# Two message-passing graph layers with segment sums and node normalisation

A Trainium2 kernel in raw Bass, and a series of changes to it. Each change is traced through the code, then its result is given.

Edges are handled in 391 groups of 512: the pool engine gathers source rows into an eight-slot ring `edge`, and the sync engine loads edge features. Layer 0 runs in steps of two groups: the tensor engine transposes and applies a two-stage MLP, the scalar engine does ReLU and copies, and the vector engine builds one-hot rows and the messages' low parts. `sum_messages` multiplies messages by the one-hots in `hot` into `ps_s`, and `accumulate` adds the result into a moving window of `acc`. Finished node chunks are staged, turned into node rows in `ps_nodes` or `ps_early` and normalised while later groups still run; layer 1 repeats this with a simpler message. Counting semaphores, for most kinds of work one per layer, order the engines.

## The inputs

The reference program's inputs, by name, type and shape:

~~~text
x: float32 [12500, 48]
src: int32 [200000]
dst: int32 [200000]
edge_attr_32: float32 [200000, 32]
edge_attr_48: float32 [200000, 48]
L0_gnn_W1: float32 [128, 128]
L0_gnn_b1: float32 [128]
L0_gnn_W2: float32 [128, 48]
L0_gnn_b2: float32 [48]
L1_gnn_eps: float32 [1]
~~~

## The kernel

This version passes the check below. Parts that the changes do not touch are left out, as marked.

~~~python
import math
from contextlib import ExitStack
import concourse.bass as bass
from concourse import mybir
F32 = mybir.dt.float32
F32R = mybir.dt.float32r
I32 = mybir.dt.int32
U32 = mybir.dt.uint32
ALU = mybir.AluOpType
ACT = mybir.ActivationFunctionType
AX = mybir.AxisListType
N = 12500
D = 48
DE = 32
H = 128
E = 200000
P = 128
TILES = 4
GE = P * TILES
UNROLL = 4
WIN = 48
GROUPS = -(-E // GE)
ITERS = -(-GROUPS // UNROLL)
LAST = GROUPS - 1 - (ITERS - 1) * UNROLL
SLOTS = ITERS * UNROLL
EPAD = SLOTS * GE
HALVES = SLOTS // 2
CHUNKS = 10
CN = N // CHUNKS
CB = 10
NP = CN // CB
PAIRS = SLOTS // 2
PARTS = 2
RING = 8
TALL = P // 2
SUMS = 2 * D + 1
MSGW = 100
HB = CB // 2
PIECES = 2 * CHUNKS
EARLY = CHUNKS - 1
NORM_ITER = ITERS - 1 - 2 * EARLY
ACCW = P * ITERS
XROWS = N + 1
TROWS = -(-(XROWS + P) // P) * P
NORM_EPS = 1e-5
PLACED = 3
BANKS = 4
SPLIT_X = 8
FIRST_PICK, LAST_PICK = SPLIT_X + PIECES // 4 + 1, 2 * ITERS - 3
SPLIT_X1 = LAST_PICK
LAST_HALVES = ((EARLY - 1, 1), (EARLY, 1))
ROUND = 1.5 * 2 ** 23
FIRST = 4
LISTED, SPLITS = 3, 4
SRC_AT = PIECES * HB * D - SLOTS * TILES
def plan(rates, last_group):
    picks, units, done, begun = [], {}, 0, None
    for s, rate in rates:
        units[s] = []
        for n in range(math.ceil(done), math.ceil(done + rate)):
            at, end = s + (n - done) / rate, s + (n + 1 - done) / rate
            if n % CHUNKS == 0:
                begun = at
            units[s].append((n // CHUNKS, n % CHUNKS))
            if n % CHUNKS == CHUNKS - 1:
                select = math.ceil(end - 0.38)
                picks.append((select + 1, math.floor(begun - 1.9), select))
        done += rate
    kept = [p for p in picks if p[0] <= last_group]
    return kept, {s: [(q, c) for q, c in u if q < len(kept)] for s, u in units.items()}
def thirds_of(products):
    n = len(products)
    return [n * k // 3 - 1 for k in (1, 2, 3)] if n >= 3 else []
def plan_pairs(first, last):
    picks, units = [], {}
# ... lines 76 to 84 left out
AHEAD = 2
PLAN0, PRODUCTS0 = plan_pairs(FIRST_PICK, LAST_PICK)
PICK0_OF = {group: q for q, (group, _, _) in enumerate(PLAN0)}
PLAN, PRODUCTS = plan([(s, 10 if s < 0 else 8 if s < UNROLL * NORM_ITER else 7) for s in range(-AHEAD, GROUPS)], GROUPS - 1)
PICK_OF = {group: q for q, (group, _, _) in enumerate(PLAN)}
THIRDS0 = {u[k] for u in PRODUCTS0.values() for k in thirds_of(u)}
THIRDS = {u[k] for s, u in PRODUCTS.items() if s >= 0 for k in thirds_of(u)}
# ... lines 92 to 95 left out
def build(nc, x, xT, src_tiles, dst_tiles, dst_groups, e32, e48, w1, w2, b1, b2, eps, ident, iota, center, normed,
          src_rows, src_columns, places, earlier, spare, out):
    ctx = ExitStack()
    with ctx:
        def sb(name, shape, dt=F32):
            return ctx.enter_context(nc.sbuf_tensor(name, shape, dt))
        def pb(name, shape, dt=F32):
            return ctx.enter_context(nc.psum_tensor(name, shape, dt))
        def sem(name):
            return ctx.enter_context(nc.semaphore(name))
        def sems(name, n):
            return [sem(f"{name}{k}") for k in range(n)]
        rows_dram = nc.dram_tensor("rows_dram", (SLOTS, P), F32, kind="Internal").ap()
        x1_dram = nc.dram_tensor("x1_dram", (N, D), F32, kind="Internal").ap()
        table = [nc.dram_tensor(f"table{n}_dram", (TROWS, D), F32, kind="Internal").ap() for n in range(2)]
# ... lines 111 to 172 left out
        spare_sb = sb("spare_sb", [P, 1])
        same = picked[:, :, :].rearrange("p f k -> p (f k)")[:, 0:P]
        same_earlier = picked[:, :, :].rearrange("p f k -> p (f k)")[:, P:2 * P]
        n_earlier = staged_sb[:, P + D:P + D + 1]
        to_spare = staged_sb[:, P + D + 1:P + D + 2]
# ... lines 178 to 180 left out
        ps_h = [pb(f"ps_h{k}", [H, GE]) for k in range(2)]
        ps_as = pb("ps_as", [P, H + 2 * WIN])
        ps_a = [ps_as[0:WIN, 0:H], ps_as[TALL:TALL + WIN, 0:H]]
        ps_s = [ps_as[0:SUMS, H + k * WIN:H + (k + 1) * WIN] for k in range(2)]
        ps_out = pb("ps_out", [P, 2 * TILES * D + CHUNKS])
        ps_m = ps_out[:, 0:2 * TILES * D].rearrange("p (g t f) -> p g t f", g=2, t=TILES)
        ps_iota = ps_out[:, 0:WIN]
        ps_places = ps_out[0:NP, 2 * TILES * D:]
        ps_nodes = pb("ps_nodes", [P, GE])
        ps_early = pb("ps_early", [P, CB * D])[:, :]
        ps_picked = [ps[:, 0:CB * D] for ps in (*ps_h, *ps_t)]
        ps_rows = ps_nodes[0:SLOTS // SPLITS, 0:SPLITS * P]
        ps_row, ps_merged = ps_t[1][:, 0:P], ps_h[1][:, 0:D]
        s_dst_g = sem("s_dst_g")
        s_dst_t = sem("s_dst_t")
        s_ident = sem("s_ident")
        s_normed = sem("s_normed")
        s_const = sem("s_const")
        s_set = sem("s_set")
# ... lines 200 to 206 left out
        s_general = sem("s_general")
        s_passed = sem("s_passed")
        s_xT = sem("s_xT")
        s_x = sem("s_x")
# ... lines 211 to 222 left out
        N_CONST = 17
        def layer_sems(n):
            per_slot = {"edges": 2 if n else RING // 2, "rows": RING, "row": PLACED, **({} if n else {"window": UNROLL})}
            counts = ("onehot", "awin", "stat", "trans", "edgeT", "pre", "h", "msgp", "sum", "high", "msg", "seg", "acc",
                      "parts", "zeroed", "places", "third", "ten", "picked", "staged", "nodes",
                      "resid", "square", "var", "std", "rstd", "norm")
            return {**{w: sems(f"s{n}_{w}", k) for w, k in per_slot.items()}, **{w: sem(f"s{n}_{w}") for w in counts}}
        def general_sems(n):
            counts = ("zeroed", "table", "idx", "edges", "dst", "rows", "trans", "edgeT", "pre", "h", "msgp", "sum",
                      "msg", "row", "same", "merged", "addend", "added", "step")
            return {w: sem(f"g{n}_{w}") for w in counts}
        S0, S1 = layer_sems(0), layer_sems(1)
        G0, G1 = general_sems(0), general_sems(1)
        block = ctx.enter_context(nc.Block())
        def wait_group(eng, s, i, u, back=0):
            if UNROLL * i + u - back < 0:
                return
            eng.wait_ge(s, i * UNROLL + (u - back + 1))
        def wait_count(eng, s, h, per, n):
            if isinstance(h, int) and per * h + n <= 0:
                return
            eng.wait_ge(s, h * per + n)
        def peeled(eng, body, count):
            body(0)
            with eng.Fori(1, count) as i:
                body(i)
        def chunk_of(i):
            late = i - NORM_ITER
            return divmod(late, 2) if 0 <= late < 2 * EARLY else None
        def layer(body, tail):
            for g in range(GROUPS + tail):
                i, u = divmod(g, UNROLL)
                body(i, u, chunk_of(i), chunk_of(i - 1))
        def layer_by_pairs(body):
            for p in range(HALVES + 3):
                body(p)
        def pair(p):
            return [g for g in (2 * p, 2 * p + 1) if p >= 0 and g < GROUPS]
        def wait_for(eng, s, g):
            if g >= 0:
                eng.wait_ge(s, g + 1)
        def piece_at(p, back):
            if p - back == 2 * ITERS - 5:
                return EARLY - 1, 1
            late = (p - back) // 2 - NORM_ITER
            return divmod(late, 2) if (p - back) % 2 == 0 and 0 <= late < 2 * EARLY - 1 else None
        def is_group(i, u):
            return 0 <= i * UNROLL + u < GROUPS
        def number(piece, after=0):
            return piece[0] * 2 + (piece[1] + after)
        def gathered(S, g):
            return TILES - 1 if g in (PICK_OF if S is S1 else PICK0_OF) else TILES
        def landed(S, g):
            return 16 * sum(gathered(S, k) for k in range(g % RING, g + 1, RING))
        def turns(q):
            return q // PLACED + 1
        def groups_of(i):
            return range(LAST + 1 if last_iteration(i) else UNROLL)
        def first_iteration(i):
            return isinstance(i, int) and i == 0
        def last_iteration(i):
            return isinstance(i, int) and i == ITERS - 1
# ... lines 285 to 299 left out
        def one(t, piece):
            return t[:, bass.ds(number(piece), 1)]
        def nodes_in_psum(piece):
            bank = ps_early if piece in LAST_HALVES else ps_nodes
            return bank[0:NP, 0:HB * D].unsqueeze(1)
        def chunks_of(nodes):
            return nodes.rearrange("p (c h) n -> p c (h n)", h=2)
        def by_chunk(sums):
            return sums[:, 0:N].rearrange("d (c n) -> d c n", c=CHUNKS)
        def by_node(dram):
            return dram.rearrange("(c p k) f -> p c (k f)", c=CHUNKS, p=NP)
        def store_chunk(sp, n, c):
            S, dram, nodes, done = ((S0, x1_dram, feats, s_x1), (S1, out, resid, s_out))[n]
            sp.wait_ge(S["norm"], number((c, 1), 1))
            sp.dma_start(by_node(dram)[:, bass.ds(c, 1)], chunks_of(nodes)[:, bass.ds(c, 1)]).then_inc(done, 16)
        @block.sync
        def _(sp):
            def load_e32(done, half, slot):
                sp.dma_start(edge[:, slot:slot + 2, :, 2 * D:P].rearrange("p g t f -> p (g t) f"),
                             e32[bass.ds(half, 1), :, :].rearrange("a p (t f) -> (a p) t f", f=DE)).then_inc(done, 16)
            def load_e48(done, half, slot):
                sp.dma_start(e48_sb[:, slot:slot + 2, :, :].rearrange("p g t f -> p (g t f)"),
                             e48[bass.ds(half, 1), :, :].rearrange("a p n -> (a p) n")).then_inc(done, 16)
# ... lines 323 to 327 left out
            def load_row(S, q, group):
                if q >= PLACED:
                    sp.wait_ge(S["places"], q - PLACED + 1)
                sp.dma_start(place_row[:, q % PLACED, :], rows_dram[group:group + 1, :].to_broadcast([NP, P])).then_inc(S["row"][q % PLACED], 16)
            def load_rows(steps):
                for q, (group, find, _) in enumerate(PLAN):
                    if find in steps:
                        load_row(S1, q, group)
            starts = []
            def loads0(p):
# ... lines 338 to 340 left out
                if p == 2 * LISTED + 6:
                    sp.wait_ge(s_rows, 1)
                    sp.dma_start(rows_dram.rearrange("(k p) e -> p k e", k=SPLITS), rows_sb.rearrange("p (k e) -> p k e", k=SPLITS)
                                 ).then_inc(s_rows_dram, 16)
                    sp.wait_ge(s_rows_dram, 16)
                for q, (group, find, _) in enumerate(PLAN0):
                    if find == p:
                        load_row(S0, q, group)
                wait_for(sp, S0["trans"], 2 * p - RING + 1)
                load_e32(S0["edges"][p % (RING // 2)], p, 2 * p % RING)
                wait_for(sp, S0["awin"], p - 2)
                for g in pair(p):
                    sp.dma_start(x_win[0:D, g % UNROLL, 0:WIN], xT[:, bass.ds(starts[g % UNROLL], WIN)]).then_inc(S0["window"][g % UNROLL], 16)
                if p in (4, 6):
                    for k in range(CHUNKS // 2 * (p // 2 - 2), CHUNKS // 2 * (p // 2 - 1)):
# ... lines 356 to 359 left out
            def loads1(i, c):
                if first_iteration(i):
                    sp.wait_ge(S0["pre"], GROUPS)
                for h in range(2):
                    wait_group(sp, S1["sum"], i, 2 * h + 1, back=UNROLL)
                    load_e48(S1["edges"][h], i * 2 + h, 2 * h)
                    if not first_iteration(i):
# ... lines 367 to 373 left out
            def loads_and_stores():
                for i in range(1, ITERS):
                    stored = i - NORM_ITER - 3
                    loads1(i, stored // 2 if stored >= 0 and stored % 2 == 0 else None)
# ... lines 378 to 396 left out
                def loads(h):
                    wait_count(sp, G["added"], h, 32 * TILES, 0)
                    sp.dma_start(idx[:, 0:2, :].rearrange("p g t -> p (g t)"),
                                 src_tiles[:, bass.ds(h * 2 * TILES, 2 * TILES)]).then_inc(G["idx"], 16)
                    (load_e48 if n else load_e32)(G["edges"], h, 0)
# ... lines 402 to 423 left out
        def _(pool):
            def gather(cols, rows_of, index, done):
                pool.indirect_dma_start(out=cols, out_offset=None, in_=rows_of,
                                        in_offset=bass.IndirectOffsetOnAxis(ap=index, axis=0)).then_inc(done, 16)
            def src_of(i, u, t):
                return src_all[:, (i * UNROLL + u) * TILES + t:(i * UNROLL + u) * TILES + t + 1]
            def thirds_before(products, step):
                return sum(len(thirds_of(u)) for s, u in products.items() if 0 <= s < step)
            def in_step(g, k):
                p = g // 2 - 2
                if k == 0:
                    wait_for(pool, S0["awin"], p)
                elif k == 1:
                    wait_for(pool, S0["msgp"], 2 * p - 4)
                elif k < 4:
                    wait_for(pool, S0["pre"], 2 * p - 4 + k)
                elif k < 7 and p >= 0 and thirds_of(PRODUCTS0.get(p, ())):
                    pool.wait_ge(S0["third"], thirds_before(PRODUCTS0, p) + k - 3)
            def in_thirds(g, t):
                step = g - 4
                if step >= 0 and t < 3 and thirds_of(PRODUCTS.get(step, ())):
                    pool.wait_ge(S1["third"], thirds_before(PRODUCTS, step) + t + 1)
            def gathers(S, rows_of, read, i):
                for u in groups_of(i):
                    g = i * UNROLL + u
                    if S is S1:
                        wait_for(pool, S[read], g - RING)
                    for t in range(gathered(S, g)):
                        if S is S0:
                            in_step(g, g % 2 * TILES + t)
                        else:
                            in_thirds(g, t)
                        gather(edge[:, g % RING, t, D:2 * D], rows_of, src_of(i, u, t), S["rows"][g % RING])
            pool.wait_ge(s_first_src, 16)
            gathers(S0, x, "trans", 0)
            def windowed():
                def others(S, rows_of, read):
                    for i in range(1, ITERS):
                        if S is S0 and i == FIRST:
                            pool.wait_ge(s_src, 16)
                        gathers(S, rows_of, read, i)
                others(S0, x, "trans")
                pool.wait_ge(s_x1, 16 * CHUNKS)
                gathers(S1, x1_dram, "sum", 0)
                others(S1, x1_dram, "sum")
            def general_layer(G, n):
                def steps(h):
                    for u in range(2):
                        pool.wait_ge(G["idx"], h * 16 + 16)
                        wait_count(pool, G["dst"], h, 2, u + 1)
                        pool.sem_inc(s_passed, 1)
                        for t in range(TILES):
                            gather(edge[:, u, t, D:2 * D], x1_dram if n else x, idx[:, u, t:t + 1], G["rows"])
                            if n == 0:
                                gather(edge[:, u, t, 0:D], x, dst_idx[:, t:t + 1], G["rows"])
                        for t in range(TILES):
                            wait_count(pool, G["addend"], h, 2 * TILES, u * TILES + t + 1)
                            pool.sem_inc(s_passed, 1)
                            pool.indirect_dma_start(out=table[n], in_=addend[:, :], in_offset=None, compute_op=ALU.add,
                                                    out_offset=bass.IndirectOffsetOnAxis(ap=target[:, :], axis=0),
                                                    ).then_inc(G["added"], 16)
                pool.wait_ge(G["table"], 16)
                peeled(pool, steps, HALVES)
            def general():
                for u in range(UNROLL):
                    pool.wait_ge(S0["rows"][u], 16 * TILES)
                general_layer(G0, 0)
                pool.wait_ge(s_x1, 16 * CHUNKS)
                general_layer(G1, 1)
            by_width(pool, general, windowed)
        @block.scalar
        def _(act):
            act.dma_start(ident_sb[:, :], ident).then_inc(s_ident, 16)
            act.dma_start(normed_sb[:, :], normed).then_inc(s_normed, 16)
            for dst, src in ((iota_sb[:, :], iota), (w2_sb[:, :], w2), (b1_sb[:, :], b1),
                             (places_sb[:, :], places), (b2_sb[:, :], b2.to_broadcast([P, D])), (res_scale[:, :], eps.to_broadcast([P, 1])),
                             *((c[k * D:(k + 1) * D, :], center) for c in (center0, center1) for k in range(2)), (w_full[:, :], w1), (earlier_sb[:, :], earlier),
                             (spare_sb[:, :], spare)):
                act.dma_start(dst, src).then_inc(s_const, 16)
            for u in range(UNROLL):
                act.dma_start(w_edge[D:P, u, :], w1[D:P, :]).then_inc(s_const, 16)
            act.wait_ge(s_const, 16 * N_CONST)
            def squares(S, slot, centred):
                nc.scalar.activation(square[:, slot:slot + 1, :], centred, ACT.Square).then_inc(S["square"], 1)
            def deviations(S, c):
                act.wait_ge(S["var"], number(c, 1))
                nc.scalar.activation(one(std, c), one(var, c), ACT.Sqrt, bias=norm_eps[0:NP, :], scale=1.0 / D).then_inc(S["std"], 1)
            def squares_of_sums(n, S, c):
                act.wait_ge(S["resid" if n else "nodes"], number(c, 1))
                squares(S, c[1], one(resid, c) if n else nodes_in_psum(c))
            def stage(S, i, c):
                act.wait_ge(S["acc"], i * UNROLL)
                nc.scalar.activation(staged[:, :].unsqueeze(1), by_chunk(acc[0:SUMS, :])[:, bass.ds(c, 1), :], ACT.Copy).then_inc(S["staged"], 1)
            def steps0(p):
                for g in pair(p):
                    wait_for(act, S0["trans"], g)
                    nc.scalar.activation(edgeT[:, g % UNROLL, :], ps_t[g % 2][:, :], ACT.Copy).then_inc(S0["edgeT"], 1)
                for g in pair(p - 2):
                    wait_for(act, S0["msgp"], pair(p - 2)[-1])
                    nc.scalar.activation(msg[:, g % UNROLL, :, 0:D], ps_m[:, g % 2, :, :], ACT.Copy).then_inc(S0["high"], 1)
                if piece_at(p, 5) is not None:
                    deviations(S0, piece_at(p, 5))
                for g in pair(p - 1):
                    wait_for(act, S0["pre"], g)
                    nc.scalar.activation(hT[:, g % 2, :], ps_h[g % 2][:, :], ACT.Relu, bias=b1_sb[:, :]).then_inc(S0["h"], 1)
                for g in pair(p - 1):
                    nc.scalar.activation(hot[:, g % UNROLL, :, :], edge[:, g % RING, :, 0:WIN], ACT.Copy)
                c = piece_at(p, 3)
                if c is not None and c[1] == 0:
                    stage(S0, (p - 3) // 2, c[0])
                if piece_at(p, 4) is not None:
                    squares_of_sums(0, S0, piece_at(p, 4))
                if p == 2 * LISTED + 3:
                    act.wait_ge(s_turned, 1)
                    nc.scalar.activation(rows_sb, ps_rows, ACT.Copy).then_inc(s_rows, 1)
            def steps1(i, u, c, before):
                if before is not None and u == 1:
                    squares_of_sums(1, S1, before)
                if is_group(i, u):
                    wait_group(act, S1["sum"], i, u)
                    nc.scalar.activation(msg[:, u, :, 0:D], pre1[:, u, :, :], ACT.Relu).then_inc(S1["high"], 1)
                if c is not None and c[1] == 0 and u == 2:
                    stage(S1, i, c[0])
                if before is not None and u == 2:
                    deviations(S1, before)
            def windowed():
                for n, S in ((0, S0), (1, S1)):
                    if n == 0:
                        layer_by_pairs(steps0)
                        act.wait_ge(S0["msg"], GROUPS)
                        nc.scalar.activation(ps_iota, iota_sb[:, :], ACT.Copy).then_inc(s_iota, 1)
                    else:
                        layer(steps1, 0)
                    for h in range(2):
                        squares_of_sums(n, S, (EARLY, h))
                    for h in range(2):
                        deviations(S, (EARLY, h))
            def norm(S):
                for m in range(PIECES + 1):
                    if m < PIECES:
                        if m >= 2:
                            act.wait_ge(S["var"], m - 1)
                        act.wait_ge(S["resid"], m + 1)
                        squares(S, m % 2, one(resid, divmod(m, 2)))
                    if m >= 1:
                        deviations(S, divmod(m - 1, 2))
            def general_steps0(h):
                for u in range(2):
                    wait_count(act, G0["trans"], h, 2, u + 1)
                    nc.scalar.activation(edgeT[:, 0, :], ps_t[0][:, :], ACT.Copy).then_inc(G0["edgeT"], 1)
                    wait_count(act, G0["pre"], h, 2, u + 1)
                    nc.scalar.activation(hT[:, 0, :], ps_h[0][:, :], ACT.Relu, bias=b1_sb[:, :]).then_inc(G0["h"], 1)
            def general_steps1(h):
                for u in range(2):
                    wait_count(act, G1["sum"], h, 2, u + 1)
                    nc.scalar.activation(pre1[:, 1, :, :], pre1[:, 0, :, :], ACT.Relu).then_inc(G1["msg"], 1)
            def general():
                peeled(act, general_steps0, HALVES)
                norm(S0)
                peeled(act, general_steps1, HALVES)
                norm(S1)
            act.wait_ge(s_set, 1)
            nc.scalar.activation(root_eps[:, :], norm_eps[:, :], ACT.Sqrt).then_inc(s_table, 1)
            act.wait_ge(s_table, 1)
            by_width(act, general, windowed)
        @block.tensor
        def _(pe):
# ... lines 591 to 598 left out
            def sum_messages(S, g):
# ... lines 600 to 602 left out
                for t in range(TILES):
                    last = nc.tensor.matmul(ps_s[g % 2], lhsT=msg[:, g % UNROLL, t, 0:SUMS], rhs=hot[:, g % UNROLL, t, :],
                                            start=(t == 0), stop=(t == TILES - 1))
                last.then_inc(S["seg"], 1)
            def output_layer(g):
                wait_for(pe, S0["h"], g)
                for t in range(TILES):
                    last = nc.tensor.matmul(ps_m[:, g % 2, t, :], lhsT=hT[:, g % 2, t * P:(t + 1) * P], rhs=w2_sb[:, :],
                                            start=True, stop=True)
                last.then_inc(S0["msgp"], 1)
# ... lines 613 to 618 left out
            def transposes(g):
                pe.wait_ge(S0["rows"][g % RING], landed(S0, g))
                for t in range(TILES):
                    if t == 1:
# ... lines 623 to 625 left out
            def edges_there(p):
                pe.wait_ge(S0["edges"][p % (RING // 2)], 16 * (p // (RING // 2)) + 16)
            def steps0(p):
                if pair(p):
                    if p < 3:
                        edges_there(p)
                    if not PRODUCTS0.get(p - 1):
                        wait_for(pe, S0["onehot"], pair(p)[-1])
                    wait_for(pe, S0["edgeT"], 2 * p - 1)
                    for g in pair(p):
                        transposes(g)
                    wait_for(pe, *((S0["stat"], 2 * p - 1) if p < 4 else (S0["acc"], 2 * p - 7)))
                    first = 2 * p % UNROLL
                    nc.tensor.matmul(ps_as[:, 0:H], lhsT=x_win[:, first:first + 2, :].rearrange("d g n -> d (g n)"), rhs=w_full[:, :],
# ... lines 640 to 658 left out
                if products:
                    wait_for(pe, S0["onehot"], pair(p + 1)[-1])
                pick_rows(S0, products[-1:], [ps_early])
                if p == 2 * LISTED + 2:
                    turn_places()
                c = piece_at(p, 4)
                if c is not None:
                    pe.wait_ge(S0["staged"], c[0] + 1)
                    if c == (EARLY - 1, 1):
                        pe.wait_ge(S0["picked"], 2 * len(PLAN0))
                    elif c != (0, 0):
                        pe.wait_ge(S0["norm"], number(c))
                    to_nodes(S0, staged, c)
            def steps1(i, u, c, before):
                if u % 2 == 0:
                    for back in (2, 1):
                        if is_group(i, u - back):
                            sum_messages(S1, i * UNROLL + u - back)
                if before is not None and u == 0:
                    pe.wait_ge(S1["staged"], before[0] + 1)
                    to_nodes(S1, staged, before)
                pick_rows(S1, PRODUCTS.get(i * UNROLL + u, ()), ps_picked)
            def pick_rows(S, products, banks):
                for q, c in products:
                    if c == 0:
                        if S is S0 and q > 0:
                            pe.wait_ge(S["picked"], 2 * q - 1)
                        pe.wait_ge(S["places"], q + 1)
                    for part in range(PARTS):
# ... lines 688 to 700 left out
            def last_to_nodes(S):
                pe.wait_ge(S["acc"], GROUPS)
                for h in range(2):
                    pe.wait_ge(S["resid" if S is S1 else "norm"], 2 * EARLY - 1 + h)
                    to_nodes(S, acc[0:SUMS, EARLY * CN:N], (EARLY, h))
            def windowed():
# ... lines 707 to 737 left out
            def general_steps1(h):
                for u in range(2):
                    merge_tiles(G1, h, u)
            def general():
                pe.wait_ge(s_known, 2)
                peeled(pe, general_steps0, HALVES)
                peeled(pe, general_steps1, HALVES)
            by_width(pe, general, windowed)
        @block.vector
        def _(dve):
            def linked(s):
                count = [0]
                def link(ins):
                    count[0] += 1
                    ins.then_inc(s, 1)
                    dve.wait_ge(s, count[0])
# ... lines 754 to 773 left out
            link(nc.vector.tensor_tensor(high[:, :], high[:, :], base[:, :], ALU.subtract))
            nc.vector.scalar_tensor_tensor(wide[:, :], high[:, :], float(WIN), late[:, :], ALU.is_ge, ALU.max).then_inc(s_wide, 1)
            dve.wait_ge(s_windows, 1)
            nc.vector.tensor_copy(base_row[:, :], ps_t[0][0:1, 0:SLOTS]).then_inc(s_known, 1)
# ... lines 778 to 789 left out
            def list_places(step):
                places = col_place[:, 0:SLOTS]
                src_col = src_all.rearrange("p (g t) -> p g t", t=TILES)[:, :, TILES - 1]
                if step == 0:
                    dve.wait_ge(s_first_src, 16)
                    dve.wait_ge(s_src, 16)
                    link(nc.vector.tensor_scalar(places, src_col, 1.0 / CB, 0.5 / CB - 0.5, ALU.mult, ALU.add))
                elif step == 1:
                    link(nc.vector.tensor_scalar(places, places, ROUND, None, ALU.add))
                elif step == 2:
                    link(nc.vector.tensor_scalar(col_rest[:, :], places, -ROUND, -float(CB), ALU.add, ALU.mult))
                else:
                    nc.vector.tensor_tensor(col_rest[:, :], col_rest[:, :], src_col, ALU.add).then_inc(s_listed, 1)
            def onehots(g, rows, numbers):
                return nc.vector.tensor_tensor(rows, numbers.unsqueeze(1).to_broadcast([P, TILES, WIN]),
                                               rel[:, g:g + 1, :].rearrange("p g t -> p (g t)").unsqueeze(2)
                                               .to_broadcast([P, TILES, WIN]), ALU.is_equal)
            starts, held = [], []
            def accumulate(S, g):
                if g % UNROLL == 0:
                    starts[:] = first_nodes(dve, held, S["acc"].name, g // UNROLL)
                first = starts[g % UNROLL]
                if S is S1 or g % 2 == 1:
                    wait_for(dve, S["acc"], g - 1)
                if S is S1 and g % 2 == 0:
                    wait_for(dve, S["seg"], min(g + 1, GROUPS - 1))
                nc.vector.tensor_tensor(acc[0:SUMS, bass.ds(first, WIN)], acc[0:SUMS, bass.ds(first, WIN)], ps_s[g % 2], ALU.add).then_inc(S["acc"], 1)
            def low_part(S, g):
                slot = g % UNROLL
                high = msg[:, slot, :, 0:D].bitcast(F32)
                if S is S0:
                    nc.vector.tensor_tensor(msg[:, slot, :, D:2 * D], ps_m[:, g % 2, :, :], high, ALU.subtract).then_inc(S["msg"], 1)
                else:
                    nc.vector.scalar_tensor_tensor(msg[:, slot, :, D:2 * D], pre1[:, slot, :, :], 0.0, high, ALU.max, ALU.subtract).then_inc(S["msg"], 1)
            def offset_messages(p):
                if pair(p):
                    wait_for(dve, S0["high"], pair(p)[-1])
                for q, (_, find, _) in enumerate(PLAN0):
                    if find == p + 2:
                        find_places(S0, q)
                for g in pair(p):
                    low_part(S0, g)
            def place_windows(p):
                if not pair(p - 3):
                    wait_for(dve, S0["awin"], p)
                for g in pair(p):
                    nc.vector.tensor_copy(w_edge[0:WIN, g % UNROLL, :], ps_a[g % 2]).then_inc(S0["stat"], 1)
            def zero_sums(read, c, pieces=1):
                dve.wait_ge(read, c * pieces + pieces)
                nc.vector.tensor_copy(by_chunk(acc[0:SUMS, :])[:, bass.ds(c, 1), :], zeros[0:SUMS, :].unsqueeze(1).to_broadcast([SUMS, 1, CN])).then_inc(S0["zeroed"], 1)
            def steps0(p):
# ... lines 841 to 843 left out
                if p == 3:
                    dve.wait_ge(s_xT, 16 * CHUNKS)
                if pair(p - 3):
                    wait_for(dve, S0["seg"], pair(p - 3)[-1])
                if pair(p):
                    place_windows(p)
                for g in pair(p - 3):
                    accumulate(S0, g)
                if 2 * LISTED <= p < 2 * LISTED + 2:
                    for step in range(2):
                        list_places(2 * (p - 2 * LISTED) + step)
                for g in pair(p + 1):
                    onehots(g, edge[:, g % RING, :, 0:WIN], iota_sb[:, :]).then_inc(S0["onehot"], 1)
                if p == 0:
                    nc.vector.memset(acc[0:SUMS, 0:N], 0.0).then_inc(s_set, 1)
                if piece_at(p, 6) is not None:
                    divide(S0, piece_at(p, 6), in_psum(piece_at(p, 6)), feats)
                offset_messages(p - 2)
                if SPLIT_X <= p < SPLIT_X + PIECES // 4:
                    dve.wait_ge(s_rows_x, 16 * CHUNKS)
                    for m in range(4 * (p - SPLIT_X), 4 * (p - SPLIT_X) + 4):
                        split(divmod(m, 2), 0)
                c = piece_at(p, 4)
                if c is not None and c[1] == 1:
                    zero_sums(S0["staged"], c[0])
                if piece_at(p, 5) is not None:
                    sum_squares(S0, piece_at(p, 5))
                for m in range(2 * EARLY):
                    if p == (2 * ITERS + 1 if m == 2 * EARLY - 1 else max(SPLIT_X1 + m // 5, 2 * (NORM_ITER + m) + 6)):
                        split(divmod(m, 2), PIECES)
            def find_places(S, q):
                dve.wait_ge(S["row"][q % PLACED], 16 * turns(q))
                nc.vector.tensor_tensor(at_place[:, q % PLACED, :, :], place_row[:, q % PLACED, :].unsqueeze(1).to_broadcast([NP, CHUNKS, P]),
                                        ps_places.unsqueeze(2).to_broadcast([NP, CHUNKS, P]), ALU.is_equal).then_inc(S["places"], 1)
            def select_rows(S, picks, q, banks):
                group = picks[q][0]
                dve.wait_ge(S["ten"], q + 1)
                nc.vector.scalar_tensor_tensor(picked[:, :, :].rearrange("p f k -> p k f"),
                                               iota_sb[:, 0:CB].unsqueeze(2).to_broadcast([P, CB, D]),
                                               col_rest[:, group:group + 1], banks[q % len(banks)].rearrange("p (k f) -> p k f", f=D),
                                               ALU.is_equal, ALU.mult).then_inc(S["picked"], 1)
                dve.wait_ge(S["picked"], 2 * q + 1)
                nc.vector.tensor_reduce(edge[:, group % RING, TILES - 1, D:2 * D], picked[:, :, :], AX.X, ALU.add).then_inc(S["picked"], 1)
            def picks_of_step(step):
                for q, (_, _, select) in enumerate(PLAN):
                    if select == step:
                        select_rows(S1, PLAN, q, ps_picked)
                for q, (_, find, _) in enumerate(PLAN):
                    if find == step:
                        find_places(S1, q)
            def steps1(i, u, c, before):
                if is_group(i, u):
                    if i * UNROLL + u in PICK_OF:
                        dve.wait_ge(S1["picked"], 2 * PICK_OF[i * UNROLL + u] + 2)
                    if u % 2 == 0:
                        dve.wait_ge(S1["edges"][u // 2], i * 16 + 16)
                    g = i * UNROLL + u
                    dve.wait_ge(S1["rows"][g % RING], landed(S1, g))
                    nc.vector.tensor_tensor(pre1[:, u, :, :], edge[:, g % RING, :, D:2 * D], e48_sb[:, u, :, :], ALU.add).then_inc(S1["sum"], 1)
                if is_group(i, u + 1):
                    onehots(g + 1, hot[:, (u + 1) % UNROLL, :, :], ps_iota)
                if u % 2 == 0:
                    for back in (2, 1):
                        if is_group(i, u - back):
                            accumulate(S1, i * UNROLL + u - back)
                if is_group(i, u):
                    wait_for(dve, S1["high"], g)
                    low_part(S1, g)
                picks_of_step(i * UNROLL + u)
                if before is not None and u == 0:
                    add_residual(S1, before)
                if before is not None and u == 2:
                    sum_squares(S1, before)
                if before is not None and u == 3:
                    divide(S1, before, in_resid(before), resid)
            def as_nodes(t):
                return t.rearrange("p c (k f) -> p (c k) f", f=D)
            def flat(t):
                return t.rearrange("p c k -> p (c k)")
            def over_features(t):
                return flat(t).unsqueeze(2).to_broadcast([NP, HB, D])
            def add_residual(S, c):
                dve.wait_ge(S["nodes"], number(c, 1))
                nc.vector.scalar_tensor_tensor(one(resid, c), one(feats, c), res_scale[0:NP, :], nodes_in_psum(c),
                                               ALU.mult, ALU.add).then_inc(S["resid"], 1)
            def sum_squares(S, c):
                dve.wait_ge(S["square"], number(c, 1))
                nc.vector.tensor_reduce(flat(one(var, c)), as_nodes(square[:, c[1]:c[1] + 1, :]), AX.X, ALU.add).then_inc(S["var"], 1)
            def divide(S, c, centred, nodes):
                dve.wait_ge(S["std"], number(c, 1))
                nc.vector.reciprocal(one(rstd, c), one(std, c)).then_inc(S["rstd"], 1)
                dve.wait_ge(S["rstd"], number(c, 1))
                nc.vector.tensor_tensor(as_nodes(one(nodes, c)), centred, over_features(one(rstd, c)), ALU.mult).then_inc(S["norm"], 1)
            def in_psum(c):
                return as_nodes(nodes_in_psum(c))
            def in_resid(c):
                return as_nodes(one(resid, c))
# ... lines 941 to 943 left out
                if done_before:
                    dve.wait_ge(S0["norm"], number(c, 1))
                nc.vector.tensor_scalar(part[0], x1, 0.0, None, ALU.add).then_inc(done, 1)
                dve.wait_ge(done, (done_before + number(c)) * PARTS + 1)
                nc.vector.tensor_tensor(part[1], x1, part[0].bitcast(F32), ALU.subtract).then_inc(done, 1)
            def windowed():
                for g in pair(0):
                    onehots(g, edge[:, g % RING, :, 0:WIN], iota_sb[:, :]).then_inc(S0["onehot"], 1)
                layer_by_pairs(steps0)
                dve.wait_ge(s_iota, 1)
                onehots(0, hot[:, 0, :, :], ps_iota)
                for h in range(2):
                    sum_squares(S0, (EARLY, h))
                for h in range(2):
                    divide(S0, (EARLY, h), in_psum((EARLY, h)), feats)
                picks_of_step(-4)
                for h in range(2):
                    split((EARLY, h), PIECES)
                picks_of_step(-3)
                picks_of_step(-2)
                zero_sums(S0["nodes"], EARLY, 2)
                picks_of_step(-1)
                dve.wait_ge(S0["zeroed"], CHUNKS)
                layer(steps1, 2)
                for h in range(2):
                    add_residual(S1, (EARLY, h))
                for h in range(2):
                    sum_squares(S1, (EARLY, h))
                for h in range(2):
                    divide(S1, (EARLY, h), in_resid((EARLY, h)), resid)
            def general_layer(G, S, n, link):
                per_half = [0]
                def steps(h):
                    count = [0]
                    def step(ins):
                        count[0] += 1
                        ins.then_inc(G["step"], 1)
                        wait_count(dve, G["step"], h, per_half[0], count[0])
                    for u in range(2):
# ... lines 983 to 990 left out
                        else:
                            dve.wait_ge(G["edges"], h * 16 + 16)
                            wait_count(dve, G["rows"], h, 32 * TILES, (u + 1) * 16 * TILES)
                            nc.vector.tensor_tensor(pre1[:, 0, :, :], edge[:, u, :, D:2 * D], e48_sb[:, u, :, :], ALU.add).then_inc(G["sum"], 1)
                        for t in range(TILES):
                            m = u * TILES + t
# ... lines 997 to 1037 left out
def kernel(**inputs):
# ... lines 1039 to 1043 left out
    def padded_rows(a, rows, fill):
        out = np.full((rows,) + a.shape[1:], fill, a.dtype)
        out[:a.shape[0]] = a
        return out
    def by_halves(a):
        f = a.shape[1]
        a = padded_rows(a, EPAD, 0).reshape(HALVES, 2, P, TILES * f)
        return np.ascontiguousarray(a.transpose(0, 2, 1, 3)).reshape(HALVES, P, 2 * TILES * f)
    def by_tiles(a, fill):
        a = padded_rows(a, EPAD, fill).reshape(SLOTS, P, TILES)
        return np.ascontiguousarray(a.transpose(1, 0, 2)).reshape(P, SLOTS * TILES)
    picked_src = np.ascontiguousarray(by_tiles(src, 0).reshape(P, PAIRS, 2, TILES)[:, :, 1, TILES - 1])
    arrays = {
# ... lines 1057 to 1069 left out
        "iota": np.tile(np.arange(WIN, dtype=np.float32), (P, 1)),
# ... lines 1071 to 1079 left out
    args = [nc.dram_tensor(k, a.shape, mybir.dt.from_np(a.dtype), kind="ExternalInput").ap() for k, a in arrays.items()]
    out = nc.dram_tensor("out", (N, D), F32, kind="ExternalOutput").ap()
# ... lines 1082 to 1084 left out
~~~

## The check

Each version is built for the chip and then run in the instruction-level simulator with its race detector on. The run must end, and the outputs must be finite and agree with the reference within bounds. A version can fail by a data race (a PSUM bank conflict among them), a semaphore race, a deadlock, NaN or inf, wrong values, a read of memory that it has not written, or a refusal by the build. The simulator fills memory that was never written with NaN and refuses most reads of bytes that still belong to an earlier tile.

## Change 1, to the kernel above

~~~diff
--- before.py
+++ after.py
@@ -446,13 +446,13 @@
             def gathers(S, rows_of, read, i):
                 for u in groups_of(i):
                     g = i * UNROLL + u
-                    if S is S1:
-                        wait_for(pool, S[read], g - RING)
+                    wait_for(pool, S[read], g - RING)
                     for t in range(gathered(S, g)):
                         if S is S0:
                             in_step(g, g % 2 * TILES + t)
                         else:
                             in_thirds(g, t)
+                        pool.sem_inc(s_passed, 1)
                         gather(edge[:, g % RING, t, D:2 * D], rows_of, src_of(i, u, t), S["rows"][g % RING])
             pool.wait_ge(s_first_src, 16)
             gathers(S0, x, "trans", 0)
@@ -518,16 +518,15 @@
                 for g in pair(p):
                     wait_for(act, S0["trans"], g)
                     nc.scalar.activation(edgeT[:, g % UNROLL, :], ps_t[g % 2][:, :], ACT.Copy).then_inc(S0["edgeT"], 1)
+                if piece_at(p, 5) is not None:
+                    deviations(S0, piece_at(p, 5))
                 for g in pair(p - 2):
                     wait_for(act, S0["msgp"], pair(p - 2)[-1])
+                    wait_for(act, S0["seg"], g - UNROLL)
                     nc.scalar.activation(msg[:, g % UNROLL, :, 0:D], ps_m[:, g % 2, :, :], ACT.Copy).then_inc(S0["high"], 1)
-                if piece_at(p, 5) is not None:
-                    deviations(S0, piece_at(p, 5))
                 for g in pair(p - 1):
                     wait_for(act, S0["pre"], g)
                     nc.scalar.activation(hT[:, g % 2, :], ps_h[g % 2][:, :], ACT.Relu, bias=b1_sb[:, :]).then_inc(S0["h"], 1)
-                for g in pair(p - 1):
-                    nc.scalar.activation(hot[:, g % UNROLL, :, :], edge[:, g % RING, :, 0:WIN], ACT.Copy)
                 c = piece_at(p, 3)
                 if c is not None and c[1] == 0:
                     stage(S0, (p - 3) // 2, c[0])
@@ -811,8 +810,8 @@
                 first = starts[g % UNROLL]
                 if S is S1 or g % 2 == 1:
                     wait_for(dve, S["acc"], g - 1)
-                if S is S1 and g % 2 == 0:
-                    wait_for(dve, S["seg"], min(g + 1, GROUPS - 1))
+                if S is S1:
+                    wait_for(dve, S["seg"], g)
                 nc.vector.tensor_tensor(acc[0:SUMS, bass.ds(first, WIN)], acc[0:SUMS, bass.ds(first, WIN)], ps_s[g % 2], ALU.add).then_inc(S["acc"], 1)
             def low_part(S, g):
                 slot = g % UNROLL
@@ -822,6 +821,8 @@
                 else:
                     nc.vector.scalar_tensor_tensor(msg[:, slot, :, D:2 * D], pre1[:, slot, :, :], 0.0, high, ALU.max, ALU.subtract).then_inc(S["msg"], 1)
             def offset_messages(p):
+                for g in pair(p):
+                    onehots(g, hot[:, g % UNROLL, :, :], iota_sb[:, :])
                 if pair(p):
                     wait_for(dve, S0["high"], pair(p)[-1])
                 for q, (_, find, _) in enumerate(PLAN0):
@@ -877,6 +878,8 @@
                                         ps_places.unsqueeze(2).to_broadcast([NP, CHUNKS, P]), ALU.is_equal).then_inc(S["places"], 1)
             def select_rows(S, picks, q, banks):
                 group = picks[q][0]
+                if q > 0:
+                    dve.wait_ge(S["picked"], 2 * q)
                 dve.wait_ge(S["ten"], q + 1)
                 nc.vector.scalar_tensor_tensor(picked[:, :, :].rearrange("p f k -> p k f"),
                                                iota_sb[:, 0:CB].unsqueeze(2).to_broadcast([P, CB, D]),
~~~

The change builds layer 0's `hot` on the vector engine instead of copying it from `edge`, moves `deviations` ahead of the `msg` copies in the scalar `steps0`, and adds or rewrites several waits. Two things are to be checked: whether each `hot` slot is written only after its earlier `sum_messages` has read it, and whether the `S0["var"]` count that `deviations` awaits can arrive before that step's `S0["high"]` increments.

In vector step `p`, `offset_messages(p - 2)` now writes `hot[:, g % UNROLL, :, :]` for groups 2p-4 and 2p-3. The slot's earlier reader is `sum_messages` of the group four lower, 2p-8 or 2p-7. The step has already passed `wait_for(dve, S0["seg"], pair(p - 3)[-1])`, which covers every group up to 2p-5, so each slot has been read before it is written.

`piece_at(163, 5)` sees 158, which gives `late` = 0 and piece (0, 0). Scalar step 163 is therefore the first to call `deviations`, and it waits for `S0["var"]` ≥ 1. The call stands ahead of the `msg` copies of `pair(161)`, groups 322 and 323, so `high` stands at 322.

The first `var` increment comes from `sum_squares(S0, piece_at(p, 5))` in vector step 163. That line follows `offset_messages(161)`, which waits for `high` ≥ 324. The scalar engine waits for `var`, and the vector engine waits for `high` copies queued behind that very wait. `msg` stays at 322, group 322 is never summed, and every engine stops.

Verdict: it deadlocks.

Result: the version deadlocked.

~~~text
DeadlockException: Deadlock detected!
simulate(): machine quiescent with 41 timeline(s) still parked — deadlock:
  core 0 I-10077: parked on SemWait { wait: SyncWait { sync_type: semaphore, id: 155, ant_name: Some("s0_msgp"), wait_mode: sem_ge_imm, wait_value: Some(325), wait_reg: None }, receive_overhead_ns: 8 }
  core 0 I-2011: parked on SemWait { wait: SyncWait { sync_type: semaphore, id: 163, ant_name: Some("s0_places"), wait_mode: sem_ge_imm, wait_value: Some(114), wait_reg: None }, receive_overhead_ns: 0 }
  core 0 I-20328: parked on SemWait { wait: SyncWait { sync_type: semaphore, id: 171, ant_name: Some("s0_var"), wait_mode: sem_ge_imm, wait_value: Some(1), wait_reg: None }, receive_overhead_ns: 8 }
[cut]
~~~

## Change 2, to the kernel above

~~~diff
--- before.py
+++ after.py
@@ -52,6 +52,7 @@
 ROUND = 1.5 * 2 ** 23
 FIRST = 4
 LISTED, SPLITS = 3, 4
+NUMBERED = 2 * LISTED + 6
 SRC_AT = PIECES * HB * D - SLOTS * TILES
 def plan(rates, last_group):
     picks, units, done, begun = [], {}, 0, None
@@ -187,6 +188,7 @@
         ps_iota = ps_out[:, 0:WIN]
         ps_places = ps_out[0:NP, 2 * TILES * D:]
         ps_nodes = pb("ps_nodes", [P, GE])
+        ps_numbers = ps_nodes[:, 0:WIN]
         ps_early = pb("ps_early", [P, CB * D])[:, :]
         ps_picked = [ps[:, 0:CB * D] for ps in (*ps_h, *ps_t)]
         ps_rows = ps_nodes[0:SLOTS // SPLITS, 0:SPLITS * P]
@@ -536,6 +538,8 @@
                 if p == 2 * LISTED + 3:
                     act.wait_ge(s_turned, 1)
                     nc.scalar.activation(rows_sb, ps_rows, ACT.Copy).then_inc(s_rows, 1)
+                    act.wait_ge(s_rows, 1)
+                    nc.scalar.activation(ps_numbers, iota_sb[:, :], ACT.Copy).then_inc(s_iota, 1)
             def steps1(i, u, c, before):
                 if before is not None and u == 1:
                     squares_of_sums(1, S1, before)
@@ -821,7 +825,11 @@
                     nc.vector.tensor_tensor(msg[:, slot, :, D:2 * D], ps_m[:, g % 2, :, :], high, ALU.subtract).then_inc(S["msg"], 1)
                 else:
                     nc.vector.scalar_tensor_tensor(msg[:, slot, :, D:2 * D], pre1[:, slot, :, :], 0.0, high, ALU.max, ALU.subtract).then_inc(S["msg"], 1)
-            def offset_messages(p):
+            def numbers0(p):
+                return ps_numbers if NUMBERED <= p < 2 * NORM_ITER else iota_sb[:, :]
+            def offset_messages(p, numbers):
+                for g in pair(p):
+                    onehots(g, hot[:, g % UNROLL, :, :], numbers)
                 if pair(p):
                     wait_for(dve, S0["high"], pair(p)[-1])
                 for q, (_, find, _) in enumerate(PLAN0):
@@ -852,13 +860,15 @@
                 if 2 * LISTED <= p < 2 * LISTED + 2:
                     for step in range(2):
                         list_places(2 * (p - 2 * LISTED) + step)
+                if p == NUMBERED:
+                    dve.wait_ge(s_iota, 1)
                 for g in pair(p + 1):
-                    onehots(g, edge[:, g % RING, :, 0:WIN], iota_sb[:, :]).then_inc(S0["onehot"], 1)
+                    onehots(g, edge[:, g % RING, :, 0:WIN], numbers0(p)).then_inc(S0["onehot"], 1)
                 if p == 0:
                     nc.vector.memset(acc[0:SUMS, 0:N], 0.0).then_inc(s_set, 1)
                 if piece_at(p, 6) is not None:
                     divide(S0, piece_at(p, 6), in_psum(piece_at(p, 6)), feats)
-                offset_messages(p - 2)
+                offset_messages(p - 2, numbers0(p))
                 if SPLIT_X <= p < SPLIT_X + PIECES // 4:
                     dve.wait_ge(s_rows_x, 16 * CHUNKS)
                     for m in range(4 * (p - SPLIT_X), 4 * (p - SPLIT_X) + 4):
@@ -950,7 +960,7 @@
                 for g in pair(0):
                     onehots(g, edge[:, g % RING, :, 0:WIN], iota_sb[:, :]).then_inc(S0["onehot"], 1)
                 layer_by_pairs(steps0)
-                dve.wait_ge(s_iota, 1)
+                dve.wait_ge(s_iota, 2)
                 onehots(0, hot[:, 0, :, :], ps_iota)
                 for h in range(2):
                     sum_squares(S0, (EARLY, h))
~~~

The change keeps node numbers in PSUM as `ps_numbers`, reads them in layer 0's `onehots` over a range of steps, and has `offset_messages` write one-hots into `hot`. Two things are to be checked: whether `ps_numbers` stays intact in `ps_nodes` from its copy to its last read, and whether all writes to one `hot` slot, on the scalar and vector engines, are ordered against each other.

Scalar step 9 copies `iota_sb` into `ps_numbers` after `act.wait_ge(s_rows, 1)`, so behind its own read of `ps_rows`. The vector engine waits for `s_iota` at step 12, and `numbers0` returns `ps_numbers` for steps 12 to 157. The first `to_nodes` into `ps_nodes` is in tensor step 162; it needs `staged` ≥ 1, sent after `acc` ≥ 316, and group 315 is accumulated in vector step 160. The numbers stay intact.

The scalar engine still copies `edge` into `hot` for `pair(p - 1)`. Group 0's copy is in step 1, behind `edgeT` of groups 2 and 3 and `hT` of groups 0 and 1, and it carries no `.then_inc`. Vector step 2 writes the same slot 0 through `offset_messages(0, numbers)`, ahead of that call's wait on `high`.

What the vector engine has waited for is `awin` ≥ 3, from tensor step 2, whose scalar wait is `edgeT` ≥ 4. That signal comes three activations before the copy, so the two writes to `hot` are unordered: a race. Both write the same 0/1 rows, so a chip would keep the same bits; the check's rule is broken.

Verdict: it fails with a data race.

Result: the version failed with a data race.

~~~text
RaceCondition: Single-core race (core 0)
WRITE(hot) without proper synchronization with prior op WRITE(hot) which is Activation instruction #27, but this WRITE is only synchronized with Activation instructions through #24.
Prior Instruction I-14996 : ACT Activation out=[dt.float32r@hot_set:[[768, 128], [1, 192]]] in=[dt.float32@edge_set:[[4096, 128], [128, 4], [1, 48]], 0, 1, 0] func=ActivationFunctionType.Copy 
Current Instruction I-40353 : DVE TensorTensor out=[dt.float32r@hot_set:[[768, 128], [1, 192]]] in=[dt.float32@iota_sb_set:[[48, 128], [0, 4], [1, 48]], dt.float32@rel_set:[[1568, 128], [1, 4], [0, 48]]] op=AluOpType.is_equal 
~~~

## Change 3, to the kernel above

~~~diff
--- before.py
+++ after.py
@@ -446,8 +446,7 @@
             def gathers(S, rows_of, read, i):
                 for u in groups_of(i):
                     g = i * UNROLL + u
-                    if S is S1:
-                        wait_for(pool, S[read], g - RING)
+                    wait_for(pool, S[read], g - RING)
                     for t in range(gathered(S, g)):
                         if S is S0:
                             in_step(g, g % 2 * TILES + t)
@@ -520,14 +519,13 @@
                     nc.scalar.activation(edgeT[:, g % UNROLL, :], ps_t[g % 2][:, :], ACT.Copy).then_inc(S0["edgeT"], 1)
                 for g in pair(p - 2):
                     wait_for(act, S0["msgp"], pair(p - 2)[-1])
+                    wait_for(act, S0["seg"], g - UNROLL)
                     nc.scalar.activation(msg[:, g % UNROLL, :, 0:D], ps_m[:, g % 2, :, :], ACT.Copy).then_inc(S0["high"], 1)
                 if piece_at(p, 5) is not None:
                     deviations(S0, piece_at(p, 5))
                 for g in pair(p - 1):
                     wait_for(act, S0["pre"], g)
                     nc.scalar.activation(hT[:, g % 2, :], ps_h[g % 2][:, :], ACT.Relu, bias=b1_sb[:, :]).then_inc(S0["h"], 1)
-                for g in pair(p - 1):
-                    nc.scalar.activation(hot[:, g % UNROLL, :, :], edge[:, g % RING, :, 0:WIN], ACT.Copy)
                 c = piece_at(p, 3)
                 if c is not None and c[1] == 0:
                     stage(S0, (p - 3) // 2, c[0])
@@ -822,6 +820,8 @@
                 else:
                     nc.vector.scalar_tensor_tensor(msg[:, slot, :, D:2 * D], pre1[:, slot, :, :], 0.0, high, ALU.max, ALU.subtract).then_inc(S["msg"], 1)
             def offset_messages(p):
+                for g in pair(p):
+                    onehots(g, hot[:, g % UNROLL, :, :], iota_sb[:, :])
                 if pair(p):
                     wait_for(dve, S0["high"], pair(p)[-1])
                 for q, (_, find, _) in enumerate(PLAN0):
@@ -877,6 +877,8 @@
                                         ps_places.unsqueeze(2).to_broadcast([NP, CHUNKS, P]), ALU.is_equal).then_inc(S["places"], 1)
             def select_rows(S, picks, q, banks):
                 group = picks[q][0]
+                if q > 0:
+                    dve.wait_ge(S["picked"], 2 * q)
                 dve.wait_ge(S["ten"], q + 1)
                 nc.vector.scalar_tensor_tensor(picked[:, :, :].rearrange("p f k -> p k f"),
                                                iota_sb[:, 0:CB].unsqueeze(2).to_broadcast([P, CB, D]),
~~~

The change builds layer 0's `hot` with `onehots` in `offset_messages` instead of a scalar-engine copy from `edge`, and adds waits on `trans`, `seg` and `picked`. Two things are to be checked: whether each `hot` slot is written after its previous `sum_messages` read and before its next one, and whether every added wait can be met without its signaller depending on the waiting engine.

`offset_messages(p - 2)` in vector step `p` writes `hot` for groups 2p-4 and 2p-3. The earlier readers of those slots are groups 2p-8 and 2p-7, and the step has waited for `seg` of `pair(p - 3)[-1]`, group 2p-5. The next read multiplies `hot` by `msg`, whose low columns `low_part` writes later in the same call with `.then_inc(S["msg"], 1)`. The vector queue is strict FIFO, so that signal covers `hot` too.

The gather of group g waits for `trans` of g-8, and those transposes need rows from gathers the pool has already issued. Scalar step `p` waits for `seg` of 2p-8 and 2p-7; their messages come from vector step p-2, fed by `high` of scalar step p-2. Tensor step `p` itself waits for `(S0["acc"], 2 * p - 7)`, which follows that `seg`, and up to there it has needed `edgeT` of 2p-1, a product of scalar step p-1.

In `select_rows`, the 2q counts of `picked` come from q earlier calls on the same queue, two each. Each wait rests on earlier work.

Verdict: it passes the check.

Result: the version passed the check.

## Change 4, on top of change 3

~~~diff
--- before.py
+++ after.py
@@ -452,6 +452,7 @@
                             in_step(g, g % 2 * TILES + t)
                         else:
                             in_thirds(g, t)
+                        pool.sem_inc(s_passed, 1)
                         gather(edge[:, g % RING, t, D:2 * D], rows_of, src_of(i, u, t), S["rows"][g % RING])
             pool.wait_ge(s_first_src, 16)
             gathers(S0, x, "trans", 0)
@@ -526,6 +527,8 @@
                 for g in pair(p - 1):
                     wait_for(act, S0["pre"], g)
                     nc.scalar.activation(hT[:, g % 2, :], ps_h[g % 2][:, :], ACT.Relu, bias=b1_sb[:, :]).then_inc(S0["h"], 1)
+                for g in pair(p - 1):
+                    nc.scalar.activation(hot[:, g % UNROLL, :, :], edge[:, g % RING, :, 0:WIN], ACT.Copy)
                 c = piece_at(p, 3)
                 if c is not None and c[1] == 0:
                     stage(S0, (p - 3) // 2, c[0])
~~~

The change increments `s_passed` before each windowed gather and adds a scalar-engine copy from `edge` into `hot` to layer 0's `steps0`. Two things are to be checked: whether the extra `s_passed` increments leave every wait's meaning unchanged, and whether the scalar copy and the `onehots` of `offset_messages` into the same `hot` slot are ordered by a semaphore.

`pool.sem_inc(s_passed, 1)` counts on `s_passed`, while each gather signals `S["rows"][g % RING]` by 16. The readers compare that semaphore with `landed`, which is 16 times the gathers of the groups sharing the ring slot. The new instruction adds nothing to `rows`, so those waits mean what they meant.

Slot 0 of `hot` now has two writers for group 0. The scalar copy runs in scalar step 1, after `edgeT` of groups 2 and 3 and after `hT` of groups 0 and 1, and it has no `.then_inc`. The vector write is `onehots(g, hot[:, g % UNROLL, :, :], iota_sb[:, :])` in vector step 2, ahead of `wait_for(dve, S0["high"], pair(p)[-1])`.

Before that write the vector step takes `awin` ≥ 3 in `place_windows`. Tensor step 2 sends it having waited for `edgeT` ≥ 4, the activation three places ahead of the copy. The `high` signal that lies behind the copy is awaited too late, so the writes to `hot` race. Both put identical 0/1 rows there, so a chip's result would not change; the check's ordering rule fails.

Verdict: it fails with a data race.

Result: the version failed with a data race.

~~~text
RaceCondition: Single-core race (core 0)
WRITE(hot) without proper synchronization with prior op WRITE(hot) which is Activation instruction #27, but this WRITE is only synchronized with Activation instructions through #24.
Prior Instruction I-18067 : ACT Activation out=[dt.float32r@hot_set:[[768, 128], [1, 192]]] in=[dt.float32@edge_set:[[4096, 128], [128, 4], [1, 48]], 0, 1, 0] func=ActivationFunctionType.Copy 
Current Instruction I-43809 : DVE TensorTensor out=[dt.float32r@hot_set:[[768, 128], [1, 192]]] in=[dt.float32@iota_sb_set:[[48, 128], [0, 4], [1, 48]], dt.float32@rel_set:[[1568, 128], [1, 4], [0, 48]]] op=AluOpType.is_equal 
~~~

## Change 5, to the kernel above

~~~diff
--- before.py
+++ after.py
@@ -52,6 +52,7 @@
 ROUND = 1.5 * 2 ** 23
 FIRST = 4
 LISTED, SPLITS = 3, 4
+NUMBERED = 2 * LISTED + 6
 SRC_AT = PIECES * HB * D - SLOTS * TILES
 def plan(rates, last_group):
     picks, units, done, begun = [], {}, 0, None
@@ -187,6 +188,7 @@
         ps_iota = ps_out[:, 0:WIN]
         ps_places = ps_out[0:NP, 2 * TILES * D:]
         ps_nodes = pb("ps_nodes", [P, GE])
+        ps_numbers = ps_nodes[:, 0:WIN]
         ps_early = pb("ps_early", [P, CB * D])[:, :]
         ps_picked = [ps[:, 0:CB * D] for ps in (*ps_h, *ps_t)]
         ps_rows = ps_nodes[0:SLOTS // SPLITS, 0:SPLITS * P]
@@ -526,8 +528,6 @@
                 for g in pair(p - 1):
                     wait_for(act, S0["pre"], g)
                     nc.scalar.activation(hT[:, g % 2, :], ps_h[g % 2][:, :], ACT.Relu, bias=b1_sb[:, :]).then_inc(S0["h"], 1)
-                for g in pair(p - 1):
-                    nc.scalar.activation(hot[:, g % UNROLL, :, :], edge[:, g % RING, :, 0:WIN], ACT.Copy)
                 c = piece_at(p, 3)
                 if c is not None and c[1] == 0:
                     stage(S0, (p - 3) // 2, c[0])
@@ -536,6 +536,8 @@
                 if p == 2 * LISTED + 3:
                     act.wait_ge(s_turned, 1)
                     nc.scalar.activation(rows_sb, ps_rows, ACT.Copy).then_inc(s_rows, 1)
+                    act.wait_ge(s_rows, 1)
+                    nc.scalar.activation(ps_numbers, iota_sb[:, :], ACT.Copy).then_inc(s_iota, 1)
             def steps1(i, u, c, before):
                 if before is not None and u == 1:
                     squares_of_sums(1, S1, before)
@@ -821,7 +823,11 @@
                     nc.vector.tensor_tensor(msg[:, slot, :, D:2 * D], ps_m[:, g % 2, :, :], high, ALU.subtract).then_inc(S["msg"], 1)
                 else:
                     nc.vector.scalar_tensor_tensor(msg[:, slot, :, D:2 * D], pre1[:, slot, :, :], 0.0, high, ALU.max, ALU.subtract).then_inc(S["msg"], 1)
-            def offset_messages(p):
+            def numbers0(p):
+                return ps_numbers if NUMBERED <= p < 2 * NORM_ITER else iota_sb[:, :]
+            def offset_messages(p, numbers):
+                for g in pair(p):
+                    onehots(g, hot[:, g % UNROLL, :, :], numbers)
                 if pair(p):
                     wait_for(dve, S0["high"], pair(p)[-1])
                 for q, (_, find, _) in enumerate(PLAN0):
@@ -858,7 +864,7 @@
                     nc.vector.memset(acc[0:SUMS, 0:N], 0.0).then_inc(s_set, 1)
                 if piece_at(p, 6) is not None:
                     divide(S0, piece_at(p, 6), in_psum(piece_at(p, 6)), feats)
-                offset_messages(p - 2)
+                offset_messages(p - 2, numbers0(p))
                 if SPLIT_X <= p < SPLIT_X + PIECES // 4:
                     dve.wait_ge(s_rows_x, 16 * CHUNKS)
                     for m in range(4 * (p - SPLIT_X), 4 * (p - SPLIT_X) + 4):
@@ -950,7 +956,7 @@
                 for g in pair(0):
                     onehots(g, edge[:, g % RING, :, 0:WIN], iota_sb[:, :]).then_inc(S0["onehot"], 1)
                 layer_by_pairs(steps0)
-                dve.wait_ge(s_iota, 1)
+                dve.wait_ge(s_iota, 2)
                 onehots(0, hot[:, 0, :, :], ps_iota)
                 for h in range(2):
                     sum_squares(S0, (EARLY, h))
~~~

The change replaces the scalar copy into `hot` with `onehots` in `offset_messages`, which for a range of steps read node numbers from a PSUM copy, `ps_numbers`. Two things are to be checked: whether the copy into `ps_numbers` is ordered before the first vector read at step `NUMBERED`, and whether nothing else writes those columns of `ps_nodes` until the last such read.

Scalar step 9 (`p == 2 * LISTED + 3`) reads `ps_rows`, waits for its own `s_rows`, then copies `iota_sb` into `ps_numbers`. `NUMBERED` is 12, so vector step 12 is the first whose `numbers0(p)` returns the PSUM copy. One step earlier, `offset_messages(9, numbers)` waits for `high` of group 19, a count of 20. The scalar engine sends that in step 11, behind the step 9 copy in its strict FIFO queue. The copy is therefore complete before vector step 12 reads it.

`numbers0` returns `ps_numbers` while p < 2 * 79 = 158, so the last read is in vector step 157. The next write to `ps_nodes` is `to_nodes` for piece (0, 0) in tensor step 162. It waits for `staged` ≥ 1; scalar step 161 stages after `acc` ≥ 316, and group 315 is accumulated in vector step 160, behind step 157's reads in vector order. The columns hold throughout. Each `hot` slot is written behind the step's wait for `seg` of `pair(p - 3)[-1]`, which covers its earlier reader.

After the layer, `dve.wait_ge(s_iota, 2)` counts both copies, so layer 1's first `onehots` waits for the one into `ps_iota`.

Verdict: it passes the check.

Result: the version passed the check.

## Change 6, on top of change 3

~~~diff
--- before.py
+++ after.py
@@ -452,6 +452,7 @@
                             in_step(g, g % 2 * TILES + t)
                         else:
                             in_thirds(g, t)
+                        pool.sem_inc(s_passed, 1)
                         gather(edge[:, g % RING, t, D:2 * D], rows_of, src_of(i, u, t), S["rows"][g % RING])
             pool.wait_ge(s_first_src, 16)
             gathers(S0, x, "trans", 0)
@@ -521,8 +522,6 @@
                     wait_for(act, S0["msgp"], pair(p - 2)[-1])
                     wait_for(act, S0["seg"], g - UNROLL)
                     nc.scalar.activation(msg[:, g % UNROLL, :, 0:D], ps_m[:, g % 2, :, :], ACT.Copy).then_inc(S0["high"], 1)
-                if piece_at(p, 5) is not None:
-                    deviations(S0, piece_at(p, 5))
                 for g in pair(p - 1):
                     wait_for(act, S0["pre"], g)
                     nc.scalar.activation(hT[:, g % 2, :], ps_h[g % 2][:, :], ACT.Relu, bias=b1_sb[:, :]).then_inc(S0["h"], 1)
~~~

The change increments `s_passed` before each windowed gather and removes the call to `deviations` from the scalar engine's `steps0`. Two things are to be checked: whether the extra `s_passed` increments leave every wait's meaning unchanged, and whether `S0["std"]` and the `std` values still reach every layer 0 `divide` that waits for them.

The added `pool.sem_inc(s_passed, 1)` raises `s_passed`; each gather still adds 16 to `S["rows"][g % RING]`, the semaphore that `landed` counts at 16 per gather. Those waits keep their meaning.

With the call gone from `steps0`, the windowed scalar path reaches `deviations(S0, ...)` for pieces (9, 0) and (9, 1), after `layer_by_pairs(steps0)` and after `act.wait_ge(S0["msg"], GROUPS)`, a count of 391. Vector step 164 is the first with `piece_at(p, 6)`, piece (0, 0), and its `divide` waits for `S0["std"]` ≥ 1. It stands ahead of `offset_messages(162)`'s place in the step, so `msg` has stopped at 324, groups 0 to 323.

The circle closes sooner as well. Tensor step 164 handles piece (0, 1) and waits for `S0["norm"]` ≥ 1, which that same `divide` would send. Scalar step 164 waits in `squares_of_sums` for `nodes` ≥ 2, the result of that tensor work. Vector waits on scalar, scalar on tensor, tensor on vector: a deadlock, with `std` at 0.

Verdict: it deadlocks.

Result: the version deadlocked.

~~~text
DeadlockException: Deadlock detected!
simulate(): machine quiescent with 37 timeline(s) still parked — deadlock:
  core 0 I-10113: parked on SemWait { wait: SyncWait { sync_type: semaphore, id: 149, ant_name: Some("s0_awin"), wait_mode: sem_ge_imm, wait_value: Some(166), wait_reg: None }, receive_overhead_ns: 8 }
  core 0 I-2016: parked on SemWait { wait: SyncWait { sync_type: semaphore, id: 149, ant_name: Some("s0_awin"), wait_mode: sem_ge_imm, wait_value: Some(166), wait_reg: None }, receive_overhead_ns: 0 }
  core 0 I-20352: parked on SemWait { wait: SyncWait { sync_type: semaphore, id: 168, ant_name: Some("s0_nodes"), wait_mode: sem_ge_imm, wait_value: Some(2), wait_reg: None }, receive_overhead_ns: 8 }
[cut]
~~~

## Change 7, on top of change 5

~~~diff
--- before.py
+++ after.py
@@ -858,8 +858,10 @@
                 if 2 * LISTED <= p < 2 * LISTED + 2:
                     for step in range(2):
                         list_places(2 * (p - 2 * LISTED) + step)
+                if p == NUMBERED:
+                    dve.wait_ge(s_iota, 1)
                 for g in pair(p + 1):
-                    onehots(g, edge[:, g % RING, :, 0:WIN], iota_sb[:, :]).then_inc(S0["onehot"], 1)
+                    onehots(g, edge[:, g % RING, :, 0:WIN], numbers0(p)).then_inc(S0["onehot"], 1)
                 if p == 0:
                     nc.vector.memset(acc[0:SUMS, 0:N], 0.0).then_inc(s_set, 1)
                 if piece_at(p, 6) is not None:
~~~

The change makes the vector engine wait on `s_iota` at step `NUMBERED` and lets the `onehots` into `edge` take their numbers from `numbers0(p)`. Two things are to be checked: whether the first `s_iota` increment can arrive without depending on vector work after that wait, and whether `ps_numbers` holds the node numbers throughout the steps in which `numbers0` returns it.

The first `s_iota` increment is on the copy into `ps_numbers` in scalar step 9, behind `s_turned` from `turn_places` in tensor step 8. The vector engine meets the new wait in step 12. One step earlier, `offset_messages(9, numbers)` waited for `high` ≥ 20, whose last two counts are sent in scalar step 11. The scalar queue is strict FIFO, so the step 9 copy lies ahead of them, and `s_iota` is already 1 when vector step 12 begins. The wait rests on no vector work behind it.

The `onehots` into `edge` read `ps_numbers` in steps 12 to 157 for `pair(p + 1)`; from step 158, 2 * `NORM_ITER`, they return to `iota_sb`. The next write into those columns of `ps_nodes` is `to_nodes` in tensor step 162, which needs `staged` ≥ 1. Scalar step 161 sends it after `acc` ≥ 316, and the 316th increment is group 315 in vector step 160.

All reads of `ps_numbers` precede that increment in the vector queue, so the numbers hold in every step that uses them.

Verdict: it passes the check.

Result: the version passed the check.
